# A change to a kernel

A Trainium2 kernel in Tile for eight cores. Each change is traced through the code before it is run; then its result is given, and at the end why.

## The inputs

From the reference program:

~~~python
kernel_name = 'mk_xattn_seq_d2_seqx_r2_84c247'
~~~

The reference program's inputs, by name, type and shape, before any split over the cores:

~~~text
x: bfloat16 [8, 224, 512]
ctx_1024: bfloat16 [8, 750, 512]
L0_xattn_W_qkv: bfloat16 [1536, 512]
L0_xattn_b_qkv: bfloat16 [1536]
L0_xattn_W_o: bfloat16 [512, 512]
L0_xattn_b_o: bfloat16 [512]
L0_xattn_ln_gamma: bfloat16 [512]
L0_xattn_ln_beta: bfloat16 [512]
L1_xattn_Wq: bfloat16 [512, 512]
L1_xattn_bq: bfloat16 [512]
L1_xattn_Wk: bfloat16 [512, 512]
L1_xattn_bk: bfloat16 [512]
L1_xattn_Wv: bfloat16 [512, 512]
L1_xattn_bv: bfloat16 [512]
L1_xattn_Wo: bfloat16 [512, 512]
L1_xattn_bo: bfloat16 [512]
L1_xattn_gamma: bfloat16 [512]
L1_xattn_beta: bfloat16 [512]
~~~

## The kernel

This version passes the check below.

~~~python
import concourse.tile as tile
import concourse.bass as bass
from concourse import mybir
from concourse.libnrt import PhysicalAddress
from concourse.masks import make_identity
from concourse.replica_groups import get_dma_mask_from_physical, logical_to_physical_core_id
def input_shard_spec():
    a = ("core_a", "core_b", "hbm")
    return {"x": (a, None, None), "ctx_1024": (a, None, None)}
KVN = [128, 128, 128, 128, 128, 110]
HALVES = [(0, 128), (128, 96)]
GROUPS = [(0, 1, 4, 5), (2, 3, 6, 7), (8, 9, 12, 13), (10, 11, 14, 15)]
SCALE = 1.0 / (32.0 ** 0.5)
def kernel(tc, ins, outs):
    nc = tc.nc
    bf = mybir.dt.bfloat16
    f32 = mybir.dt.float32
    AF = mybir.ActivationFunctionType
    ALU = mybir.AluOpType
    out = outs[0]
    import contextlib
    with contextlib.ExitStack() as es:
        sb = es.enter_context(tc.tile_pool(name="sbp", bufs=1))
        wk = es.enter_context(tc.tile_pool(name="wkp", bufs=2))
        ps_s = es.enter_context(tc.tile_pool(name="ps_s", bufs=2, space=bass.MemoryType.PSUM))
        ps_a = es.enter_context(tc.tile_pool(name="ps_a", bufs=1, space=bass.MemoryType.PSUM))
        ps_c = es.enter_context(tc.tile_pool(name="ps_c", bufs=1, space=bass.MemoryType.PSUM))
        ps_m = es.enter_context(tc.tile_pool(name="ps_m", bufs=2, space=bass.MemoryType.PSUM))
        ident = sb.tile([128, 128], bf, name="ident")
        make_identity(nc, ident[:])
        mhalf = sb.tile([128, 1], f32, name="mhalf")
        nc.gpsimd.memset(mhalf[:], -0.5)
        ctx_n = sb.tile([128, 6, 512], bf, name="ctx_n")
        x_n = sb.tile([128, 2, 512], bf, name="x_n")
        cx = ins["ctx_1024"]
        qkv = ins["L0_xattn_W_qkv"]
        c5 = cx[0, 0:640, :].rearrange("(k p) d -> p k d", p=128)
        wkn = sb.tile([128, 2, 512], bf, name="wkn")
        wqn = sb.tile([128, 2, 512], bf, name="wqn")
        wk_src = qkv[512:1024, :].rearrange("(t p) i -> p t i", p=128)
        wq_src = qkv[0:512, :].rearrange("(t p) i -> p t i", p=128)
        nc.sync.dma_start(out=wkn[:, 0, :], in_=wk_src[:, 0, :])
        nc.sync.dma_start(out=ctx_n[:, 0:2, :], in_=c5[:, 0:2, :])
        nc.sync.dma_start(out=ctx_n[:, 2:4, :], in_=c5[:, 2:4, :])
        nc.sync.dma_start(out=wqn[:, 0, :], in_=wq_src[:, 0, :])
        nc.sync.dma_start(out=x_n[:, 0, :], in_=ins["x"][0, 0:128, :])
        nc.sync.dma_start(out=ctx_n[:, 4, :], in_=c5[:, 4, :])
        nc.sync.dma_start(out=ctx_n[:110, 5, :], in_=cx[0, 640:750, :])
        nc.sync.dma_start(out=wkn[:, 1, :], in_=wk_src[:, 1, :])
        nc.sync.dma_start(out=x_n[:96, 1, :], in_=ins["x"][0, 128:224, :])
        nc.sync.dma_start(out=wqn[:, 1, :], in_=wq_src[:, 1, :])
        biasA_n = sb.tile([12, 128], bf, name="biasA_n")
        biasB_n = sb.tile([20, 128], bf, name="biasB_n")
        def row(ap):
            return ap.rearrange("(t p) -> t p", p=128)
        nc.gpsimd.dma_start(out=biasA_n[:], in_=row(ins["L0_xattn_b_qkv"][:]))
        for i, nm in enumerate(["L1_xattn_bq", "L1_xattn_bk", "L0_xattn_ln_gamma", "L0_xattn_ln_beta", "L1_xattn_bv"]):
            nc.gpsimd.dma_start(out=biasB_n[4 * i:4 * i + 4, :], in_=row(ins[nm][:]))
        BQ = [0, 12]
        BK = [4, 16]
        G0, B0 = 20, 24
        BV = [8, 28]
        WT = {}
        def loadw(nm, ap):
            t = sb.tile([128, 4, 512], bf, name="wt_" + nm)
            nc.sync.dma_start_transpose(out=t[:], in_=ap)
            WT[nm] = t
        WT["k0"] = sb.tile([128, 4, 512], bf, name="wt_k0")
        WT["q0"] = sb.tile([128, 4, 512], bf, name="wt_q0")
        def bcast(nm, ap, eng=None):
            t = sb.tile([128, 512], bf, name=nm)
            (eng or nc.sync).dma_start(out=t[:], in_=ap.partition_broadcast(128))
            return t
        loadw("v0", qkv[1024:1536, :])
        nc.sync.dma_start_transpose(out=WT["k0"][:, :, 256:512], in_=qkv[768:1024, :])
        nc.sync.dma_start_transpose(out=WT["q0"][:, :, 256:512], in_=qkv[256:512, :])
        loadw("k1", ins["L1_xattn_Wk"][:, :])
        loadw("o0", ins["L0_xattn_W_o"][:, :])
        bob = [bcast("bob0", ins["L0_xattn_b_o"][:])]
        loadw("q1", ins["L1_xattn_Wq"][:, :])
        loadw("v1", ins["L1_xattn_Wv"][:, :])
        bob.append(bcast("bob1", ins["L1_xattn_bo"][:]))
        gb0 = bcast("gb0", ins["L0_xattn_ln_gamma"][:])
        bb0 = bcast("bb0", ins["L0_xattn_ln_beta"][:])
        loadw("o1", ins["L1_xattn_Wo"][:, :])
        gb1 = bcast("gb1", ins["L1_xattn_gamma"][:])
        bb1 = bcast("bb1", ins["L1_xattn_beta"][:])
        P = []
        for i in range(24):
            t = sb.tile([128, 2, 4, 128], bf, name=f"P{i}")
            if i >= 12:
                nc.gpsimd.memset(t[:, :, :, 96:128], 0.0)
            P.append(t)
        pcount = [0]
        ctxT = sb.tile([128, 4, 768], bf, name="ctxT")
        xT = sb.tile([128, 4, 224], bf, name="xT")
        x1T = sb.tile([128, 4, 224], bf, name="x1T")
        biasT = sb.tile([128, 32], f32, name="biasT")
        KT = [sb.tile([128, 4, 768], bf, name=f"KT{l}") for l in range(2)]
        QT = [sb.tile([128, 4, 224], bf, name=f"QT{l}") for l in range(2)]
        V = [sb.tile([128, 6, 16, 33], bf, name=f"V{l}") for l in range(2)]
        for l in range(2):
            nc.gpsimd.memset(KT[l][:, :, 750:768], 0.0)
            nc.gpsimd.memset(V[l][:, :, :, 32:33], 1.0)
        def T(dst_ps, src, n):
            nc.tensor.transpose(dst_ps, src, ident[:n, :n])
        TAGS = {"m": ps_m, "s": ps_s, "c": ps_c, "av": ps_a}
        ct = ["c"]
        def pro_ps(tag):
            return TAGS[tag].tile([128, 4, 128], bf, name="ptr", tag=tag)
        def evac(dst, src, eng):
            if eng == 0:
                nc.vector.tensor_copy(dst, src)
            else:
                nc.scalar.copy(dst, src)
        def tr_ctx(k, eng, tag):
            n = KVN[k]
            pt = pro_ps(tag)
            for j in range(4):
                T(pt[:, j, :n], ctx_n[:n, k, j * 128:(j + 1) * 128], n)
            evac(ctxT[:, :, k * 128:k * 128 + n], pt[:, :, :n], eng)
        def tr_x(hf, eng, tag):
            q0, qn = HALVES[hf]
            pt = pro_ps(tag)
            for j in range(4):
                T(pt[:, j, :qn], x_n[:qn, hf, j * 128:(j + 1) * 128], qn)
            evac(xT[:, :, q0:q0 + qn], pt[:, :, :qn], eng)
        def tr_w(nm, src, t, eng, tag):
            pt = pro_ps(tag)
            for j in range(4):
                T(pt[:, j, :], src[:, t, j * 128:(j + 1) * 128], 128)
            evac(WT[nm][:, :, t * 128:(t + 1) * 128], pt[:], eng)
        def tr_bias(src, n, off, tag="c"):
            pt = TAGS[tag].tile([128, 20], bf, name="ptb", tag=tag)
            T(pt[:, :n], src[:, :], n)
            nc.vector.tensor_copy(biasT[:, off:off + n], pt[:, :n])
        KC = [(0, 512), (512, 238)]
        KC = [(0, 512), (512, 238), (0, 256), (256, 256)]
        def kproj(l, t, c, act=False):
            c0, cn = KC[c]
            pk = ps_m.tile([128, 512], f32, name="pk", tag="m")
            for j in range(4):
                nc.tensor.matmul(pk[:, :cn], WT[f"k{l}"][:, j, t * 128:(t + 1) * 128],
                                 ctxT[:, j, c0:c0 + cn], start=(j == 0), stop=(j == 3))
            bias = biasT[:, BK[l] + t:BK[l] + t + 1]
            if act:
                nc.scalar.activation(KT[l][:, t, c0:c0 + cn], pk[:, :cn], AF.Identity, bias=bias)
            else:
                nc.vector.tensor_scalar(KT[l][:, t, c0:c0 + cn], pk[:, :cn], bias, None, op0=ALU.add)
        def vproj(l, k, act=False):
            n = KVN[k]
            pv = ps_m.tile([128, 16, 32], f32, name="pv", tag="m")
            for j in range(4):
                nc.tensor.matmul(pv[:n], ctxT[:, j, k * 128:k * 128 + n], WT[f"v{l}"][:, j, :],
                                 start=(j == 0), stop=(j == 3))
            if act:
                nc.scalar.copy(V[l][:n, k, :, 0:32], pv[:n])
            else:
                nc.vector.tensor_copy(V[l][:n, k, :, 0:32], pv[:n])
        def qproj0(t, q0=0, q1=224, tag="c"):
            pq = TAGS[tag].tile([128, 224], f32, name="pq", tag=tag)
            for j in range(4):
                nc.tensor.matmul(pq[:, :q1 - q0], WT["q0"][:, j, t * 128:(t + 1) * 128], xT[:, j, q0:q1],
                                 start=(j == 0), stop=(j == 3))
            nc.vector.tensor_scalar(QT[0][:, t, q0:q1], pq[:, :q1 - q0], biasT[:, BQ[0] + t:BQ[0] + t + 1], None, op0=ALU.add)
        def qproj1(hf):
            q0, qn = HALVES[hf]
            pq = TAGS[ct[0]].tile([128, 4, 128], f32, name="pq1", tag=ct[0])
            for t in range(4):
                for j in range(4):
                    nc.tensor.matmul(pq[:, t, :qn], WT["q1"][:, j, t * 128:(t + 1) * 128],
                                     x1T[:, j, q0:q0 + qn], start=(j == 0), stop=(j == 3))
            nc.vector.tensor_tensor(QT[1][:, :, q0:q0 + qn], pq[:, :, :qn],
                                    biasT[:, BQ[1]:BQ[1] + 4].unsqueeze(2).to_broadcast([128, 4, qn]), op=ALU.add)
        dens = sb.tile([128, 2, 2, 2, 8], f32, name="dens")
        nc.gpsimd.memset(dens[:], 1.0)
        ones = sb.tile([128, 1], f32, name="ones")
        nc.gpsimd.memset(ones[:], 1.0)
        xr1 = [sb.tile([128, 512], f32, name=f"xr1_{hf}") for hf in range(2)]
        xhl = [sb.tile([128, 512], bf, name=n) for n in ("xhi", "xlo")]
        yo_t = [sb.tile([128, 512], bf, name=f"yo{hf}") for hf in range(2)]
        res = {}
        pows = {}
        xr = {}
        ctxT_o = {(l, hf): sb.tile([128, 4, 128], bf, name=f"co{l}{hf}") for l in range(2) for hf in range(2)}
        STEPS = [(l, hf, sg, kind) for l in range(2) for hf in range(2) for sg in range(2) for kind in (0, 2, 1)]
        loc = {}
        def scores(i, parts):
            l, hf, sg, kind = STEPS[i]
            q0, qn = HALVES[hf]
            ss = {p: ps_s.tile([128, 2, 4, 128], f32, name=f"s{p}", tag="s") for p in parts}
            pp = {p: P[(2 * i + p) % len(P)] for p in parts}
            if kind < 2:
                seq = [(2 * sg + kind, k, k) for k in range(4)]
            else:
                seq = [(2 * sg + r, 4 + e, 2 * r + e) for r in range(2) for e in range(2)]
            for t, k, slot in seq:
                for g in range(4):
                    p = g // 2
                    if p not in parts:
                        continue
                    nc.tensor.matmul(ss[p][:, g % 2, slot, :qn], KT[l][32 * g:32 * g + 32, t, k * 128:(k + 1) * 128],
                                     QT[l][32 * g:32 * g + 32, t, q0:q0 + qn], start=True, stop=True,
                                     tile_position=(32 * g, 0))
                    loc[l, hf, 4 * t + g, k] = (pp[p], g % 2, slot)
            for p in parts:
                nc.scalar.activation(pp[p][:, :, :, :qn], ss[p][:, :, :, :qn], AF.Exp, scale=SCALE)
        avt = {}
        KORD = [[0, 1, 2, 3, 4, 5], [4, 5, 0, 1, 2, 3]]
        def av_part(l, hf, t, first, last, tag="av"):
            if first:
                avt[l, hf] = TAGS[tag].tile([128, 8, 33], f32, name="av", tag=tag)
            av = avt[l, hf]
            for h in range(4 * t, 4 * t + 4):
                for i, k in enumerate(KORD[t % 2]):
                    p, b, slot = loc[l, hf, h, k]
                    n = KVN[k]
                    nc.tensor.matmul(av[:, h % 8, :], p[:n, b, slot, :], V[l][:n, k, h, :], start=(i == 0), stop=(i == 5))
            if last:
                normalise(l, hf, t, av, 0 if not first or t % 2 == 0 else 4, 4 * (t % 2) + 4)
        def av_heads(l, hf, t, hs, new=False, tag="av", norm=None):
            if new:
                avt[l, hf] = TAGS[tag].tile([128, 8, 33], f32, name="av", tag=tag)
            av = avt[l, hf]
            for h in hs:
                for i, k in enumerate(KORD[t % 2]):
                    p, b, slot = loc[l, hf, h, k]
                    n = KVN[k]
                    nc.tensor.matmul(av[:, h % 8, :], p[:n, b, slot, :], V[l][:n, k, h, :], start=(i == 0), stop=(i == 5))
            if norm:
                normalise(l, hf, t, av, *norm)
        norm = {}
        def after(ins, t):
            if (1, 1, t) in norm:
                tc.add_manual_dep(ins.ins, norm[1, 1, t].ins.name, mybir.DependencyInfo(mybir.DependencyClass.NoSync, mybir.DependencyReason.DATA), reason="order")
        def normalise(l, hf, t, av, a, z):
            q0, qn = HALVES[hf]
            d = dens[:qn, l, hf, t // 2, a:z]
            nc.vector.reciprocal(d, av[:qn, a:z, 32])
            cn = wk.tile([128, 8, 32], bf, name="cn", tag="cn")
            norm[l, hf, t] = nc.vector.tensor_tensor(cn[:qn, a:z], av[:qn, a:z, 0:32], d.unsqueeze(2).to_broadcast([qn, z - a, 32]), op=ALU.mult)
            cnt[l, hf, t] = (cn, [(2 * (t // 2) + x, x) for x in range(a // 4, z // 4)])
        cnt = {}
        def tc_part(l, hf, t, act=False):
            q0, qn = HALVES[hf]
            cn, js = cnt[l, hf, t]
            tag = "m" if act else ct[0]
            pt = TAGS[tag].tile([128, 2, 128], bf, name="ptc", tag=tag)
            cf = cn[:].rearrange("p h d -> p (h d)")
            for i, (j, x) in enumerate(js):
                T(pt[:, i, :qn], cf[:qn, x * 128:(x + 1) * 128], qn)
            j0, jn = js[0][0], len(js)
            if act:
                for i in range(jn):
                    nc.scalar.activation(ctxT_o[l, hf][:, j0 + i, :qn], pt[:, i, :qn], AF.Identity,
                                         bias=biasT[:, BV[l] + j0 + i:BV[l] + j0 + i + 1])
                return
            nc.vector.tensor_tensor(ctxT_o[l, hf][:, j0:j0 + jn, :qn], pt[:, :jn, :qn],
                                    biasT[:, BV[l] + j0:BV[l] + j0 + jn].unsqueeze(2).to_broadcast([128, jn, qn]), op=ALU.add)
        pot = {}
        def po_part(l, hf, js):
            q0, qn = HALVES[hf]
            if js[0] == 0 and (l, hf) != (1, 1):
                pot[l, hf] = TAGS[ct[0]].tile([128, 512], f32, name="po", tag=ct[0])
            po = pot[l, hf]
            for j in js:
                nc.tensor.matmul(po[:qn], ctxT_o[l, hf][:, j, :qn], WT[f"o{l}"][:, j, :],
                                 start=(j == 0 and (l, hf) != (1, 1)), stop=(j == 3))
            if js[-1] == 3 and (l, hf) != (1, 1):
                ln_part(l, hf)
        def seed_alloc():
            pot[1, 1] = ps_m.tile([128, 512], f32, name="po", tag="m")
        def seed_po(i):
            qn = HALVES[1][1]
            nc.tensor.matmul(pot[1, 1][:qn], ident[:qn, :qn], xhl[i][:qn], start=(i == 0), stop=False)
        lnx = {}
        def ln_part(l, hf):
            q0, qn = HALVES[hf]
            po = pot[l, hf]
            y = wk.tile([128, 512], f32, name="y", tag="y")
            nc.vector.tensor_tensor(y[:qn], po[:qn], xr[l, hf][:qn], op=ALU.add)
            st = wk.tile([128, 6], f32, name="st", tag="st")
            nc.vector.bn_stats(st[:qn], y[:qn])
            mv = wk.tile([128, 2], f32, name="mv", tag="mv")
            nc.vector.bn_aggr(mv[:qn], st[:qn])
            ve = wk.tile([128, 1], f32, name="ve", tag="ve")
            nc.vector.tensor_scalar_add(ve[:qn], mv[:qn, 1:2], 1e-5)
            rs = wk.tile([128, 1], f32, name="rs", tag="rs")
            pows[l, hf] = nc.gpsimd.tensor_tensor(rs[:qn], ve[:qn], mhalf[:qn], op=ALU.pow)
            if l == 0:
                xh = wk.tile([128, 512], bf, name="xh", tag="xh")
                nc.vector.tensor_scalar(xh[:qn], y[:qn], mv[:qn, 0:1], rs[:qn], op0=ALU.subtract, op1=ALU.mult)
                lnx[hf] = xh
            else:
                lna.append((y, mv, rs))
        lna = []
        def ln_mid():
            y, mv, rs = lna.pop()
            qn = HALVES[0][1]
            tt = wk.tile([128, 512], f32, name="tt", tag="tt")
            ins = nc.vector.scalar_tensor_tensor(tt[:qn], y[:qn], mv[:qn, 0:1], gb1[:qn], op0=ALU.subtract, op1=ALU.mult)
            after(ins, 1)
            lna.append((tt, rs))
        def ln_end():
            tt, rs = lna.pop()
            qn = HALVES[0][1]
            ins = nc.vector.scalar_tensor_tensor(yo_t[0][:qn], tt[:qn], rs[:qn], bb1[:qn], op0=ALU.mult, op1=ALU.add)
            after(ins, 2)
        NB = HALVES[1][1]
        stB = sb.tile([128, 6], f32, name="stB")
        mvB = sb.tile([128, 2], f32, name="mvB")
        veB = sb.tile([128, 1], f32, name="veB")
        rsB = sb.tile([128, 1], f32, name="rsB")
        ttB = sb.tile([128, 512], f32, name="ttB")
        CUTS = (slice(0, 256), slice(256, 512))
        def ln_head(ve):
            po = pot[1, 1]
            nc.vector.bn_stats(stB[:NB], po[:NB])
            nc.vector.bn_aggr(mvB[:NB], stB[:NB])
            nc.vector.tensor_scalar_add(ve[:NB], mvB[:NB, 1:2], 1e-5)
            for c in CUTS:
                nc.vector.scalar_tensor_tensor(ttB[:NB, c], po[:NB, c], mvB[:NB, 0:1], gb1[:NB, c], op0=ALU.subtract, op1=ALU.mult)
        def ln_tail():
            nc.gpsimd.tensor_tensor(rsB[:NB], veB[:NB], mhalf[:NB], op=ALU.pow)
            for c in CUTS:
                nc.vector.scalar_tensor_tensor(yo_t[1][:NB, c], ttB[:NB, c], rsB[:NB], bb1[:NB, c], op0=ALU.mult, op1=ALU.add)
        def exact_softmax():
            ct[0] = "m"
            for l in range(2):
                for hf, (q0, qn) in enumerate(HALVES):
                    if l == 1:
                        qproj1(hf)
                    for hb in range(2):
                        av = ps_a.tile([128, 8, 33], f32, name="fav", tag="av")
                        for h in range(8 * hb, 8 * hb + 8):
                            t, g = h // 4, h % 4
                            sc = ps_s.tile([128, 2, 512], f32, name="fs", tag="s")
                            for c in range(2):
                                nc.tensor.matmul(sc[:qn, c, :375], QT[l][32 * g:32 * g + 32, t, q0:q0 + qn],
                                                 KT[l][32 * g:32 * g + 32, t, c * 375:(c + 1) * 375], start=True, stop=True,
                                                 tile_position=(32 * g, 0))
                            nm = wk.tile([128, 1], f32, name="nm", tag="nm")
                            nc.vector.reduce_max(nm[:qn], sc[:qn, :, :375], axis=mybir.AxisListType.XY)
                            nc.scalar.mul(nm[:qn], nm[:qn], -SCALE)
                            pq = wk.tile([128, 2, 375], bf, name="fp", tag="fp")
                            nc.scalar.activation(pq[:qn], sc[:qn, :, :375], AF.Exp, scale=SCALE, bias=nm[:qn])
                            pf = pq[:].rearrange("p c k -> p (c k)")
                            pt = ps_m.tile([128, 6, 128], bf, name="fpt", tag="m")
                            pT = wk.tile([128, 6, 128], bf, name="fpT", tag="fpT")
                            for k in range(6):
                                T(pt[:KVN[k], k, :qn], pf[:qn, k * 128:k * 128 + KVN[k]], qn)
                            nc.scalar.copy(pT[:, 0:5, :qn], pt[:, 0:5, :qn])
                            nc.scalar.copy(pT[:110, 5, :qn], pt[:110, 5, :qn])
                            for k in range(6):
                                nc.tensor.matmul(av[:qn, h % 8, :], pT[:KVN[k], k, :qn], V[l][:KVN[k], k, h, :],
                                                 start=(k == 0), stop=(k == 5))
                        normalise(l, hf, 2 * hb + 1, av, 0, 8)
                        tc_part(l, hf, 2 * hb + 1)
                    if (l, hf) == (1, 1):
                        seed_alloc()
                        seed_po(0)
                        seed_po(1)
                    po_part(l, hf, [0, 1, 2, 3])
                    if (l, hf) == (1, 0):
                        norm.clear()
                        ln_mid()
                        ln_end()
                    if (l, hf) == (1, 1):
                        ve = wk.tile([128, 1], f32, name="ve", tag="ve")
                        ln_head(ve)
                        nc.gpsimd.tensor_copy(veB[:qn], ve[:qn])
                    if l == 0:
                        tx_part(hf)
        def tx_part(hf, tag="av"):
            q0, qn = HALVES[hf]
            xh = lnx[hf]
            pt = TAGS[tag].tile([128, 4, 128], bf, name="ptx", tag=tag)
            for j in range(4):
                T(pt[:, j, :qn], xh[:qn, j * 128:(j + 1) * 128], qn)
            for j in range(4):
                nc.vector.tensor_scalar(x1T[:, j, q0:q0 + qn], pt[:, j, :qn], biasT[:, G0 + j:G0 + j + 1],
                                        biasT[:, B0 + j:B0 + j + 1], op0=ALU.mult, op1=ALU.add)
            t = xr1[hf]
            nc.gpsimd.tensor_tensor(t[:qn], xh[:qn], gb0[:qn], op=ALU.mult)
            nc.gpsimd.tensor_tensor(t[:qn], t[:qn], bb0b[:qn], op=ALU.add)
            xr[1, hf] = t
            if hf == 1:
                hi, lo = xhl
                nc.gpsimd.tensor_copy(hi[:qn], t[:qn])
                nc.gpsimd.tensor_tensor(lo[:qn], t[:qn], hi[:qn], op=ALU.subtract)
                xr[1, hf] = (hi, lo)
        warm = sb.tile([128, 128], bf, name="warm")
        nc.vector.memset(warm[:], 0.5)
        wps = ps_a.tile([128, 128], f32, name="wps", tag="av")
        for hf, (q0, qn) in enumerate(HALVES):
            t = sb.tile([128, 512], f32, name=f"xr0_{hf}")
            nc.gpsimd.tensor_tensor(t[:qn], x_n[:qn, hf, :], bob[0][:qn], op=ALU.add)
            xr[0, hf] = t
        bb0b = sb.tile([128, 512], f32, name="bb0b")
        nc.gpsimd.tensor_tensor(bb0b[:], bb0[:], bob[1][:], op=ALU.add)
        S = lambda i: scores(i, (0, 1))
        S0 = lambda i: scores(i, (0,))
        S1 = lambda i: scores(i, (1,))
        AV = lambda l, hf, t: av_part(l, hf, t, t % 2 == 0, t % 2 == 1)
        K, VV, Q, TC, PO, TX, Q1 = kproj, vproj, qproj0, tc_part, po_part, tx_part, qproj1
        ALL = [0, 1, 2, 3]
        def check_range(name, dv, shape, tag):
            okt = sb.tile([128] + shape, f32, name=name + "_ok")
            okc = sb.tile([128, 1], f32, name=name + "_n")
            flag = sb.tile([1, 1], mybir.dt.int32, name=name)
            total = 128
            for n in shape:
                total *= n
            nc.vector.tensor_scalar(okt[:], dv, 1e15, None, op0=ALU.is_le)
            nc.vector.scalar_tensor_tensor(okt[:], dv, 1e-25, okt[:], op0=ALU.is_ge, op1=ALU.mult, accum_out=okc[:])
            pf = TAGS[tag].tile([1, 1], f32, name="pflag", tag=tag)
            nc.tensor.matmul(pf[:], ones[:], okc[:], start=True, stop=True)
            nc.vector.tensor_scalar(flag[:], pf[:], total - 0.5, None, op0=ALU.is_lt)
            return flag
        with tc.manual_schedule(engines={mybir.EngineType.PE}):
            def W(n, tag="m"):
                for _ in range(n):
                    wt = TAGS[tag].tile([128, 512], f32, name="wt", tag=tag)
                    nc.tensor.matmul(wt[:], ident[:], ctxT[:, 0, 0:512], start=True, stop=True)
            def H():
                wt = ps_m.tile([128, 512], f32, name="wt", tag="m")
                nc.tensor.matmul(wt[:, :256], ident[:], ctxT[:, 0, 0:256], start=True, stop=True)
            for _ in range(18):
                nc.tensor.matmul(wps[:], warm[:], warm[:], start=True, stop=True)
            tr_w("k0", wkn, 0, 0, "m")
            tr_ctx(0, 1, "s")
            tr_ctx(1, 0, "s")
            tr_bias(biasA_n, 12, 0, "m")
            tr_ctx(2, 1, "c")
            tr_ctx(3, 0, "av")
            K(0, 0, 2)
            tr_w("q0", wqn, 0, 1, "m")
            tr_x(0, 0, "s")
            K(0, 0, 3, True)
            Q(0, 0, 128, "c")
            tr_ctx(4, 1, "av")
            tr_ctx(5, 0, "m")
            S(0)
            tr_w("k0", wkn, 1, 0, "av")
            K(0, 0, 1); tr_x(1, 0, "c"); K(0, 1, 1); tr_w("q0", wqn, 1, 0, "av"); Q(0, 128, 224, "c"); VV(0, 0, True); Q(1); K(0, 1, 0)
            S(1)
            tr_bias(biasB_n, 20, 12); VV(0, 1, True); K(0, 2, 0)
            S(2)
            Q(2); VV(0, 2, True); K(0, 2, 1)
            S(3)
            K(0, 3, 1); Q(3); VV(0, 3, True)
            S(4)
            K(0, 3, 0); VV(0, 4, True)
            S(5)
            VV(0, 5, True); K(1, 0, 0)
            S(6)
            AV(0, 0, 0); AV(0, 0, 1); K(1, 0, 1)
            S(7)
            AV(0, 0, 2); TC(0, 0, 1); AV(0, 0, 3); K(1, 1, 0, True); TC(0, 0, 3)
            S(8)
            K(1, 1, 1, True); PO(0, 0, ALL)
            S(9)
            AV(0, 1, 0); K(1, 2, 0, True); AV(0, 1, 1); K(1, 2, 1, True)
            S(10)
            VV(1, 0); TX(0); K(1, 3, 0, True)
            S(11)
            TC(0, 1, 1); Q1(0); AV(0, 1, 2)
            S(12)
            AV(0, 1, 3); VV(1, 1)
            S(13)
            TC(0, 1, 3); VV(1, 2); PO(0, 1, ALL)
            S(14)
            VV(1, 3, True); K(1, 3, 1, True)
            S(15)
            VV(1, 4, True); VV(1, 5, True); TX(1, "m")
            S(16)
            AV(1, 0, 0); Q1(1)
            S(17)
            AV(1, 0, 1); av_part(1, 0, 2, True, False, "m")
            S0(18); av_heads(1, 0, 3, (12, 13))
            S1(18); av_heads(1, 0, 3, (14, 15), norm=(0, 8))
            S0(19); TC(1, 0, 1); seed_alloc(); seed_po(0)
            S1(19); TC(1, 0, 3); seed_po(1)
            S0(20); av_heads(1, 1, 0, (0, 1), new=True)
            S1(20); av_heads(1, 1, 0, (2, 3))
            flagA = check_range("flagA", dens[:, :, 0].rearrange("p a c d -> p a (c d)"), [2, 16], "m")
            S0(21); PO(1, 0, [0, 1])
            S1(21); PO(1, 0, [2, 3])
            S0(22); av_heads(1, 1, 1, (4, 5))
            S1(22); av_heads(1, 1, 1, (6, 7), norm=(0, 8)); ln_mid()
            S0(23); av_heads(1, 1, 2, (8, 9), new=True, tag="m")
            S1(23); av_heads(1, 1, 2, (10, 11), norm=(0, 4)); ln_end(); TC(1, 1, 1); W(1, "s")
            av_heads(1, 1, 3, (12, 13, 14, 15), new=True, norm=(4, 8))
            TC(1, 1, 2, True); PO(1, 1, [0, 1])
            TC(1, 1, 3); PO(1, 1, [2])
            flag = check_range("flag", dens[:].rearrange("p a b c d -> p (a b c d)"), [64], "av")
            PO(1, 1, [3])
        ln_head(veB)
        PIECES = [(0, 0, 512), (1, 0, 256), (1, 256, 512)]
        ev = [sb.tile([128, 7, c1 - c0], bf, name=f"ev{i}") for i, (hf, c0, c1) in enumerate(PIECES)]
        EV = [ev[i][:HALVES[hf][1]] for i, (hf, c0, c1) in enumerate(PIECES)]
        POOL, SP = mybir.EngineType.Pool, mybir.EngineType.SP
        def phys_map(arm):
            rank = arm.logical % 8
            base = arm.logical - rank
            phys = [logical_to_physical_core_id(base + r, arm.node_id_4) for r in range(8)]
            return rank, phys, [get_dma_mask_from_physical(p, phys[0]) for p in phys[1:]]
        def send(cc, pieces):
            for arm in tc.SwitchCoreId([POOL], n=128):
                rank, phys, masks = phys_map(arm)
                for i in pieces if rank else ():
                    hf, c0, c1 = PIECES[i]
                    qn = HALVES[hf][1]
                    pa = PhysicalAddress.from_phys(phys[0], node_id=arm.node_id_4)
                    cc.remote_dma(ev[i][:qn, rank - 1, :], yo_t[hf][:qn, c0:c1], remote_sem=cc.sems[i],
                                  pid=pa.pnc, routing_id=pa.rid, dma_engine_mask=masks[rank - 1])
        def receive(cc):
            for arm in tc.SwitchCoreId([POOL, SP], n=128):
                rank, phys, masks = phys_map(arm)
                if not rank:
                    cc.wait_entry_barrier(synchronizes=EV)
                    for i, (hf, c0, c1) in enumerate(PIECES):
                        q0, qn = HALVES[hf]
                        cc.wait_inc(cc.sems[i], sum(bin(m).count("1") for m in masks), acquire=[EV[i]])
                        nc.sync.dma_start(out=out[1:8, q0:q0 + qn, c0:c1].rearrange("b p f -> p b f"), in_=EV[i])
        def own(eng, hf):
            q0, qn = HALVES[hf]
            eng.dma_start(out=out[0, q0:q0 + qn, :], in_=yo_t[hf][:qn])
        with tc.collective(replica_groups=[list(range(8))], shared_outs=EV, sems=3) as cc:
            for sig in cc.barrier_signals:
                tc.add_manual_dep(sig, pows[1, 0].ins.name, mybir.DependencyInfo(mybir.DependencyClass.NoSync, mybir.DependencyReason.DATA), reason="late")
            lateA = nc.values_load(flagA[0:1, 0:1], engines=[POOL], min_val=0, max_val=1)
            with tc.If(lateA == 0):
                cc.rebase()
                send(cc, [0])
            unsafe = nc.values_load(flag[0:1, 0:1], min_val=0, max_val=1)
            with tc.If(unsafe > 0):
                exact_softmax()
                with tc.If(lateA > 0):
                    send(cc, [0])
            own(nc.sync, 0)
            ln_tail()
            own(nc.scalar, 1)
            cc.rebase()
            send(cc, [1, 2])
            receive(cc)
~~~

## The check

Each version is built for the chip and then run in the instruction-level simulator with its race detector on. The run must end, and the outputs must be finite and agree with the reference within bounds. A version can fail by a data race, a semaphore race, a deadlock, NaN or inf, wrong values, a read of memory that it has not written, or a refusal by the build. The simulator fills memory that was never written with NaN and refuses most reads of bytes that still belong to an earlier tile. Tile gives a tile its slot at its first write; tiles of one tag take their slots in the order in which the code first writes them, while other ready work may be reordered; a deadlock over slots is found when the kernel is built.

## Change 1, to the kernel above

~~~diff
--- before.py
+++ after.py
@@ -173,7 +173,11 @@
             nc.vector.tensor_tensor(QT[1][:, :, q0:q0 + qn], pq[:, :, :qn],
                                     biasT[:, BQ[1]:BQ[1] + 4].unsqueeze(2).to_broadcast([128, 4, qn]), op=ALU.add)
         dens = sb.tile([128, 2, 2, 2, 8], f32, name="dens")
-        nc.gpsimd.memset(dens[:], 1.0)
+        sums = sb.tile([128, 2, 2, 3], f32, name="sums")
+        nc.gpsimd.memset(sums[:], 0.0)
+        okv = sb.tile([1, 6], f32, name="okv")
+        one6 = sb.tile([1, 6], f32, name="one6")
+        nc.gpsimd.memset(one6[:], 1.0)
         ones = sb.tile([128, 1], f32, name="ones")
         nc.gpsimd.memset(ones[:], 1.0)
         xr1 = [sb.tile([128, 512], f32, name=f"xr1_{hf}") for hf in range(2)]
@@ -230,6 +234,7 @@
             if norm:
                 normalise(l, hf, t, av, *norm)
         norm = {}
+        spread = sb.tile([128, 8], f32, name="spread")
         def after(ins, t):
             if (1, 1, t) in norm:
                 tc.add_manual_dep(ins.ins, norm[1, 1, t].ins.name, mybir.DependencyInfo(mybir.DependencyClass.NoSync, mybir.DependencyReason.DATA), reason="order")
@@ -239,6 +244,9 @@
             nc.vector.reciprocal(d, av[:qn, a:z, 32])
             cn = wk.tile([128, 8, 32], bf, name="cn", tag="cn")
             norm[l, hf, t] = nc.vector.tensor_tensor(cn[:qn, a:z], av[:qn, a:z, 0:32], d.unsqueeze(2).to_broadcast([qn, z - a, 32]), op=ALU.mult)
+            i = max(t - 1, 0)
+            nc.vector.scalar_tensor_tensor(spread[:qn, :z - a], av[:qn, a:z, 32], 1.0, d, op0=ALU.mult, op1=ALU.add,
+                                           accum_out=sums[:qn, hf, l, i:i + 1])
             cnt[l, hf, t] = (cn, [(2 * (t // 2) + x, x) for x in range(a // 4, z // 4)])
         cnt = {}
         def tc_part(l, hf, t, act=False):
@@ -304,27 +312,28 @@
         def ln_end():
             tt, rs = lna.pop()
             qn = HALVES[0][1]
-            ins = nc.vector.scalar_tensor_tensor(yo_t[0][:qn], tt[:qn], rs[:qn], bb1[:qn], op0=ALU.mult, op1=ALU.add)
+            c0, c1 = CUTS
+            ins = nc.vector.scalar_tensor_tensor(yo_t[0][:qn, c0], tt[:qn, c0], rs[:qn], bb1[:qn, c0], op0=ALU.mult, op1=ALU.add)
+            nc.gpsimd.tensor_scalar(tt[:qn, c1], tt[:qn, c1], rs[:qn], 1.0, op0=ALU.mult, op1=ALU.mult)
+            nc.gpsimd.tensor_tensor(yo_t[0][:qn, c1], tt[:qn, c1], bb1[:qn, c1], op=ALU.add)
             after(ins, 2)
         NB = HALVES[1][1]
-        stB = sb.tile([128, 6], f32, name="stB")
-        mvB = sb.tile([128, 2], f32, name="mvB")
-        veB = sb.tile([128, 1], f32, name="veB")
-        rsB = sb.tile([128, 1], f32, name="rsB")
-        ttB = sb.tile([128, 512], f32, name="ttB")
         CUTS = (slice(0, 256), slice(256, 512))
-        def ln_head(ve):
+        def ln_B():
             po = pot[1, 1]
-            nc.vector.bn_stats(stB[:NB], po[:NB])
-            nc.vector.bn_aggr(mvB[:NB], stB[:NB])
-            nc.vector.tensor_scalar_add(ve[:NB], mvB[:NB, 1:2], 1e-5)
+            st = sb.tile([128, 6], f32, name="stB")
+            mv = sb.tile([128, 2], f32, name="mvB")
+            rs = sb.tile([128, 1], f32, name="rsB")
+            tt = sb.tile([128, 512], f32, name="ttB")
+            nc.vector.bn_stats(st[:NB], po[:NB])
+            nc.vector.bn_aggr(mv[:NB], st[:NB])
+            nc.gpsimd.tensor_scalar(rs[:NB], mv[:NB, 1:2], 1e-5, -0.5, op0=ALU.add, op1=ALU.pow)
             for c in CUTS:
-                nc.vector.scalar_tensor_tensor(ttB[:NB, c], po[:NB, c], mvB[:NB, 0:1], gb1[:NB, c], op0=ALU.subtract, op1=ALU.mult)
-        def ln_tail():
-            nc.gpsimd.tensor_tensor(rsB[:NB], veB[:NB], mhalf[:NB], op=ALU.pow)
+                nc.vector.scalar_tensor_tensor(tt[:NB, c], po[:NB, c], mv[:NB, 0:1], gb1[:NB, c], op0=ALU.subtract, op1=ALU.mult)
             for c in CUTS:
-                nc.vector.scalar_tensor_tensor(yo_t[1][:NB, c], ttB[:NB, c], rsB[:NB], bb1[:NB, c], op0=ALU.mult, op1=ALU.add)
+                nc.vector.scalar_tensor_tensor(yo_t[1][:NB, c], tt[:NB, c], rs[:NB], bb1[:NB, c], op0=ALU.mult, op1=ALU.add)
         def exact_softmax():
+            poB = pot[1, 1]
             ct[0] = "m"
             for l in range(2):
                 for hf, (q0, qn) in enumerate(HALVES):
@@ -366,9 +375,8 @@
                         ln_mid()
                         ln_end()
                     if (l, hf) == (1, 1):
-                        ve = wk.tile([128, 1], f32, name="ve", tag="ve")
-                        ln_head(ve)
-                        nc.gpsimd.tensor_copy(veB[:qn], ve[:qn])
+                        nc.vector.tensor_copy(poB[:qn], pot[1, 1][:qn])
+                        pot[1, 1] = poB
                     if l == 0:
                         tx_part(hf)
         def tx_part(hf, tag="av"):
@@ -404,19 +412,13 @@
         AV = lambda l, hf, t: av_part(l, hf, t, t % 2 == 0, t % 2 == 1)
         K, VV, Q, TC, PO, TX, Q1 = kproj, vproj, qproj0, tc_part, po_part, tx_part, qproj1
         ALL = [0, 1, 2, 3]
-        def check_range(name, dv, shape, tag):
-            okt = sb.tile([128] + shape, f32, name=name + "_ok")
-            okc = sb.tile([128, 1], f32, name=name + "_n")
-            flag = sb.tile([1, 1], mybir.dt.int32, name=name)
-            total = 128
-            for n in shape:
-                total *= n
-            nc.vector.tensor_scalar(okt[:], dv, 1e15, None, op0=ALU.is_le)
-            nc.vector.scalar_tensor_tensor(okt[:], dv, 1e-25, okt[:], op0=ALU.is_ge, op1=ALU.mult, accum_out=okc[:])
-            pf = TAGS[tag].tile([1, 1], f32, name="pflag", tag=tag)
-            nc.tensor.matmul(pf[:], ones[:], okc[:], start=True, stop=True)
-            nc.vector.tensor_scalar(flag[:], pf[:], total - 0.5, None, op0=ALU.is_lt)
-            return flag
+        def check_range(name, hfs, tag):
+            flag = sb.tile([1, 1], f32, name=name)
+            pf = TAGS[tag].tile([1, 6], f32, name="pflag", tag=tag)
+            for i, hf in enumerate(hfs):
+                nc.tensor.matmul(pf[:], ones[:], sums[:, hf].rearrange("p a b -> p (a b)"), start=(i == 0), stop=(i == len(hfs) - 1))
+            nc.vector.scalar_tensor_tensor(okv[:], pf[:], 1e15, one6[:], op0=ALU.is_le, op1=ALU.mult, accum_out=flag[:])
+            return flag[0:1, 0:1].bitcast(mybir.dt.int32)
         with tc.manual_schedule(engines={mybir.EngineType.PE}):
             def W(n, tag="m"):
                 for _ in range(n):
@@ -483,7 +485,7 @@
             S1(19); TC(1, 0, 3); seed_po(1)
             S0(20); av_heads(1, 1, 0, (0, 1), new=True)
             S1(20); av_heads(1, 1, 0, (2, 3))
-            flagA = check_range("flagA", dens[:, :, 0].rearrange("p a c d -> p a (c d)"), [2, 16], "m")
+            flagA = check_range("flagA", (0,), "m")
             S0(21); PO(1, 0, [0, 1])
             S1(21); PO(1, 0, [2, 3])
             S0(22); av_heads(1, 1, 1, (4, 5))
@@ -493,9 +495,8 @@
             av_heads(1, 1, 3, (12, 13, 14, 15), new=True, norm=(4, 8))
             TC(1, 1, 2, True); PO(1, 1, [0, 1])
             TC(1, 1, 3); PO(1, 1, [2])
-            flag = check_range("flag", dens[:].rearrange("p a b c d -> p (a b c d)"), [64], "av")
+            flag = check_range("flag", (0, 1), "av")
             PO(1, 1, [3])
-        ln_head(veB)
         PIECES = [(0, 0, 512), (1, 0, 256), (1, 256, 512)]
         ev = [sb.tile([128, 7, c1 - c0], bf, name=f"ev{i}") for i, (hf, c0, c1) in enumerate(PIECES)]
         EV = [ev[i][:HALVES[hf][1]] for i, (hf, c0, c1) in enumerate(PIECES)]
@@ -529,17 +530,18 @@
         with tc.collective(replica_groups=[list(range(8))], shared_outs=EV, sems=3) as cc:
             for sig in cc.barrier_signals:
                 tc.add_manual_dep(sig, pows[1, 0].ins.name, mybir.DependencyInfo(mybir.DependencyClass.NoSync, mybir.DependencyReason.DATA), reason="late")
-            lateA = nc.values_load(flagA[0:1, 0:1], engines=[POOL], min_val=0, max_val=1)
-            with tc.If(lateA == 0):
+            FINE = 0x40C00000
+            okA = nc.values_load(flagA, engines=[POOL], min_val=0, max_val=FINE)
+            with tc.If(okA == FINE):
                 cc.rebase()
                 send(cc, [0])
-            unsafe = nc.values_load(flag[0:1, 0:1], min_val=0, max_val=1)
-            with tc.If(unsafe > 0):
+            ok = nc.values_load(flag, min_val=0, max_val=FINE)
+            with tc.If(ok < FINE):
                 exact_softmax()
-                with tc.If(lateA > 0):
+                with tc.If(okA < FINE):
                     send(cc, [0])
-            own(nc.sync, 0)
-            ln_tail()
+            own(nc.scalar, 0)
+            ln_B()
             own(nc.scalar, 1)
             cc.rebase()
             send(cc, [1, 2])
~~~

### Trace

1. Hunks in order.
 - (a) The memset of `dens` goes. New SBUF tiles are `sums` [128,2,2,3] set to 0, `okv` [1,6] and `one6` [1,6] set to 1.
 - (b) `spread` [128,8] is added, and `normalise` gains a `scalar_tensor_tensor` with an accumulator into `sums[:qn, hf, l, i:i+1]`.
 - (c) `ln_end` is split: columns 0..255 on VectorE, 256..511 on GpSimd.
 - (d) `ln_head`, `ln_tail` and `veB` become `ln_B`, with `rs` from a GpSimd add/pow.
 - (e) `exact_softmax` saves `poB`, later copies the new `pot[1, 1]` into it and rebinds it.
 - (f) `check_range` becomes matmuls of `ones` with `sums` and one compare; the flag is f32 read as int32.
 - (g) The two calls change, and `ln_head(veB)` before the collective goes.
 - (h) The Ifs compare with `FINE`; `own(…, 0)` moves to the scalar queue; `ln_B()` follows the Ifs.

2. Hunk (a): without the memset, does anything read unwritten `dens`? The old readers outside `normalise` were the two `check_range` calls, and both now read `sums`. What is left is `d = dens[:qn, l, hf, t // 2, a:z]`, written by `nc.vector.reciprocal(d, …)` and read just after over the same slice. No unwritten element is reached.

3. Hunk (b), indices. `i = max(t - 1, 0)` gives t=1→0, t=2→1, t=3→2.
 - First trips: AV(0,0,1) has `first` False, so a=0, z=8, into sums[:128,0,0,0]. AV(0,0,3) goes into column 2.
 - Middle: AV(1,0,1) goes into [0,1,0]. `av_part(1, 0, 2, True, False, "m")` does not normalise, and `av_heads(1,0,3)` with norm (0,8) goes into [0,1,2].
 - Last: (1,1) has t=1 (0,8), t=2 (0,4) and t=3 (4,8), so columns 0, 1 and 2 with no overwrite.

 Unused columns, and rows 96..127 for hf=1, keep the memset's 0.

4. Are the operands legal? In0 `av[:qn, a:z, 32]` is in PSUM. In1 `d` is in SBUF, so there is one PSUM tensor input; the PSUM page of the Trainium skill says a second one reads as zeros. Output `spread[:qn, :z - a]` has the same [qn, z-a] shape, in f32. All partitions start at 0. The accumulator is f32. `d` is written by the preceding VectorE reciprocal; the DRAIN would not protect that read, but both go through tracked tiles, so Tile places the wait. The extra read of `av` only delays that slot's release; the next "av" tile waits for DVE work whose inputs are already issued.

5. Hunk (f). Does `pf` [1,6] add correctly? `sums[:, hf]` is [128,2,3], flattened to [128,6]; lhsT is [128,1]. For `(0,)` one matmul has start and stop. For `(0, 1)` the first starts and the second stops, with no other group in that bank between. The written columns are of the order of 1024 × 750, near 1e6, and the unused ones are 0, all below 1e15. `okv` is six ones and the accumulator is their sum, 6.0 = 1.5·2², bits 0x40C00000 = `FINE`.

 Can the count miss 6.0? A NaN or inf column gives 0, hence a smaller positive float with smaller bits, so `ok < FINE` takes the exact path. All possible values lie within `min_val=0, max_val=FINE`, and FINE is below 2^31. The flag is written as f32 and only its read is bitcast, so the accumulator's rejection of int32 is not met.

6. When are the flags formed? flagA stands after S1(20); its hf=0 entries end with (1,0,3) after S1(18), earlier in PE order. In "m" the seeded `pot[1, 1]` holds one slot, and `pf` takes the other. The last flag comes after t=3's normalise and uses "av", free once DVE has read that `av`. Nothing in PE order before these matmuls depends on them.

7. Hunk (c). `CUTS` is assigned after `ln_end` is defined but before it is called, so the closure finds it. `ln_mid` writes `tt` over all 512 columns. GpSimd scales columns 256..511 in place by pointer `rs`, times 1.0, then adds bf16 `bb1` into bf16 `yo_t[0]`. All are SBUF. Halves are disjoint, and both are tracked before `send(cc, [0])` and `own`. The Pool-to-Pool read stays on the same partitions, hence on the same core.

8. Hunk (d). GpSimd reads `mv` and writes `rs`, both SBUF, so no PSUM operand reaches it. The op is (var+1e-5)^-0.5, the same value as before; ALU pow was already used on that engine in `tensor_tensor`. The Trainium skill does not say whether the scalar form takes pow, which remains a small doubt. The VectorE lines read `po` (PSUM) with `gb1` (SBUF). `veB` has no remaining reader; `mhalf` is still written and used by `ln_part`.

9. Hunks (e) and (g). `pot[1, 1]` now lives in one "m" slot through the Ifs until `ln_B`. Does `exact_softmax` ever need two "m" slots at once? Its "m" tiles in code order are:
 - `pq1`, released by the add.
 - `fpt`, released by two scalar copies.
 - `ptc`, released by the bias add.
 - `po`, whose matmuls need `ctxT_o` from earlier `ptc` tiles and which `ln_part` ends.
 - At (1,1) the new seeded tile, after the last `ptc`; it ends with the copy into `poB`.

 Each one finishes without a later "m" tile, so the remaining slot cycles. Slots come from a free pool, as the main path shows: `pflag`, `av` and `ptc` all pass through "m" while the seed tile is held. No cycle forms.

10. The copy `nc.vector.tensor_copy(poB[:qn], pot[1, 1][:qn])` has one PSUM input and an f32 PSUM output, which is legal. `poB` is bound before `seed_alloc` replaces the entry, and `pot[1, 1] = poB` restores it, so `ln_B` reads the main tile on either path. On the fast path that tile holds the finished accumulation from `PO(1, 1, [3])`. `qn` is 96 there, equal to NB.

11. Hunk (h). `okA` is loaded for POOL only and used with `send`, which switches on POOL. If okA is bad, ok covers hf=0 as well and is bad too, so piece 0 is sent exactly once. `own(nc.scalar, 0)` only changes the issuing queue. `ln_B` writes `yo_t[1]` before `own(nc.scalar, 1)` and `send(cc, [1, 2])`. Barrier and semaphore counts are untouched.

12. Weighing: no fault was found. The riskiest new access is `ln_B`'s late read of `pot[1, 1]`, whose slot stays held through `exact_softmax`; `pot[1, 1] = poB` and the one-slot cycling of step 9 close it. Residual doubts are the builder's acceptance of the GpSimd add/pow form and of a compare with a large constant. A pass is forecast.

Verdict before the run: it passes the check (chance of passing: 77 in 100).

### Result

The version was refused by the build.

~~~text
AssertionError: tensor_scalar on nc.gpsimd: op0=add and op1=pow must each be one of bypass, add, subtract, mult, max, min, is_equal, is_gt, is_ge, is_le, is_lt, the Pool engine's TENSOR_SCALAR op set (neuron-cc: NCC_IXCG966 "Instruction engine check failed (Pool)"; a bit-vector op pair is a Vector-engine-only form there, NCC_IBIR766). not_equal and the bit-vector ops run on nc.vector.tensor_scalar; divide, pow, mod and abs_max on neither engine's tensor_scalar
~~~

## Trying a fix

Step 8 named this form and left it as a doubt. The refused call is `nc.gpsimd.tensor_scalar(rs[:NB], mv[:NB, 1:2], 1e-5, -0.5, op0=ALU.add, op1=ALU.pow)` in `ln_B`: `add` is in the Pool set, `pow` is not. The repair can form variance plus 1e-5 and raise it by the accepted `tensor_tensor` with `mhalf`, as `ln_part` does. VectorE's `tensor_scalar` refuses `pow` too, so moving the pair would not help. `ln_end`'s GpSimd `mult`/`mult` is allowed.

~~~diff
--- before.py
+++ after.py
@@ -328,5 +328,6 @@
             nc.vector.bn_stats(st[:NB], po[:NB])
             nc.vector.bn_aggr(mv[:NB], st[:NB])
-            nc.gpsimd.tensor_scalar(rs[:NB], mv[:NB, 1:2], 1e-5, -0.5, op0=ALU.add, op1=ALU.pow)
+            nc.vector.tensor_scalar_add(rs[:NB], mv[:NB, 1:2], 1e-5)
+            nc.gpsimd.tensor_tensor(rs[:NB], rs[:NB], mhalf[:NB], op=ALU.pow)
             for c in CUTS:
                 nc.vector.scalar_tensor_tensor(tt[:NB, c], po[:NB, c], mv[:NB, 0:1], gb1[:NB, c], op0=ALU.subtract, op1=ALU.mult)
~~~

Both calls have forms that `ln_part` already uses, and the GpSimd one works in place on the same 96 partitions, as `tx_part` does with `t`. `rs` and `mhalf` are tracked SBUF tiles, so no tile or slot is added. The refusal may have hidden a later fault: the range of `values_load` up to `FINE`, the bitcast flag, or the "m" slot held through `exact_softmax`. Each traces as sound, so a pass is more likely than not. Chance of passing: 77 in 100.

The patched version passed the check.

The run confirms that the refused form was the only thing the check objected to; the patched version was not run on a chip. The patch cures the fault for the check. It gives up the single GpSimd instruction for `rs`: the add is on VectorE again. The add could likely stay on GpSimd with `op0=ALU.add, op1=ALU.mult` and 1.0, both in the permitted set, but no run tested that.

## Why change 1 failed

The rule comes from the message: each op of a GpSimd `tensor_scalar` must be in the set that this form allows, whatever the engine's other forms take. Before the change the add was a VectorE `tensor_scalar_add` and the power a GpSimd `tensor_tensor` against `mhalf`, so no `tensor_scalar` carried `pow`. The patch returns to that pair, and the value is the same.

On a chip. The build refuses this version, so no program exists and nothing reaches a chip.

The trace in hindsight. Step 8 reached the deciding line and stopped short. It noted that "ALU pow was already used on that engine in `tensor_tensor`" and left "a small doubt"; step 12 then forecast a pass. Legality of an op in one instruction form was weighed as evidence for another.

The printed code gave a hint, though not proof: every reciprocal square root in the passing kernel, in `ln_part` and across `ln_head` and `ln_tail`, spends a VectorE add, a constant tile `mhalf` of -0.5 and a GpSimd `tensor_tensor`, where one fused scalar instruction would be shorter. The change kept `mhalf` only for `ln_part`.

Step 12 also ranked the late read of `pot[1, 1]` as the riskiest access, above an operand form that step 8 had left open. The patched version leaves those slot lines alone and passed the check. The arithmetic of step 5 (`FINE` as the bits of 6.0) holds on recount.

To carry over. When a change writes a `tensor_scalar`, check each of its ops against the set that this form takes on its engine. That GpSimd's `tensor_tensor` takes `pow` says nothing of its `tensor_scalar`, and by the message neither GpSimd's nor VectorE's `tensor_scalar` takes it.
